# A change to a kernel

A Trainium2 kernel in raw Bass. Each change is traced through the code before it is run; then its result is given, and at the end why.

## The inputs

From the reference program:

~~~python
kernel_name = 'mk_decoder_preln_d1_seqx_r4_4d487b'
~~~

The reference program's inputs, by name, type and shape:

~~~text
x: float32 [8, 256, 256]
ctx_1024: float32 [8, 256, 256]
itok_SxS2_0_2016: int32 [256, 256]
L0_attn_Wq: float32 [256, 256]
L0_attn_Wk: float32 [256, 256]
L0_attn_Wv: float32 [256, 256]
L0_attn_Wo: float32 [256, 256]
L0_attn_gw: float32 [1, 16]
L0_attn_sw: float32 [1, 16]
L0_xattn_igate_w: float32 [8, 768]
L0_xattn_igate_b: float32 [8]
L0_xattn_fgate_w: float32 [8, 768]
L0_xattn_fgate_b: float32 [8]
L0_xattn_rpe: float32 [2017, 256]
L0_xattn_ln_w: float32 [256]
L0_xattn_ln_b: float32 [256]
L0_ffn_rn_g: float32 [256]
L0_ffn_rn_b: float32 [256]
L0_ffn_router_w: float32 [8, 256]
L0_ffn_router_b: float32 [8]
L0_ffn_ln_g: float32 [8, 256]
L0_ffn_ln_b: float32 [8, 256]
L0_ffn_w1: float32 [8, 256, 1024]
L0_ffn_b1: float32 [8, 1024]
L0_ffn_w2: float32 [8, 1024, 256]
L0_ffn_b2: float32 [8, 256]
~~~

## The kernel

This version passes the check below. Parts that the changes do not touch are left out, as marked.

~~~python
from contextlib import ExitStack
import numpy as np
import concourse.bass as bass
from concourse import mybir
from concourse.bass import ds
F32 = mybir.dt.float32
I32 = mybir.dt.int32
U32 = mybir.dt.uint32
ALU = mybir.AluOpType
ACT = mybir.ActivationFunctionType
AX = mybir.AxisListType.X
P = 128
B, S, D = 8, 256, 256
# ... lines 14 to 16 left out
E, I = 8, 1024
# ... lines 18 to 22 left out
C_ID, C_TRI, C_TRIREV, C_ONE, C_BLK = 0, 128, 256, 384, 512
# ... lines 24 to 27 left out
NT = 2 * B * S // P + E * (P - 1) // P
# ... lines 29 to 89 left out
def build(nc, x_d, ctx_d, ctxr_d, idx_d, cst_d, wqT_d, wkT_d, wvT_d, woT_d, wk_d, gw_d, sw_d, wg_d, gb_d,
          rpe_d, lnw_d, lnb_d, rng_d, rnb_d, rw_d, rb_d, lg_d, lb_d, w1_d, b1_d, w2_d, b2_d, out_d):
    ctx = ExitStack()
    with ctx:
# ... lines 94 to 116 left out
        ones = cst[:, C_ONE:C_ONE + P]
# ... lines 118 to 137 left out
        pswide = ctx.enter_context(nc.psum_tensor("ps", [P, 8 * 512], F32))
        psum = [pswide[:, k * 512:(k + 1) * 512] for k in range(8)]
        slots = sb("slots", [P, 2 * T], I32)
        tile_e = sb("tile_e", [P, NT], I32)
# ... lines 142 to 155 left out
        def bank(k, *shape):
            n = int(np.prod(shape))
            a = psum[k][:, 0:n]
            if len(shape) == 1:
                return a
            names = [f"d{j}" for j in range(len(shape))]
            return a.rearrange(f"p ({' '.join(names)}) -> p {' '.join(names)}", **dict(zip(names, shape)))
# ... lines 163 to 360 left out
        def tokens_tensor(pe):
# ... lines 362 to 377 left out
            def turn(dst, src, done):
# ... lines 379 to 381 left out
                mm.then_inc(done, 1)
# ... lines 383 to 407 left out
            def feature(b, o, w, done):
# ... lines 409 to 412 left out
                mm.then_inc(done, 1)
# ... lines 414 to 430 left out
            def cum(b):
# ... lines 432 to 435 left out
                pe.matmul(o[:, 1], ones, lgg[b % 2][:, 0:1, :].to_broadcast([P, NRC, HA]), start=False, stop=True) \
# ... lines 437 to 571 left out
        def tokens_scalar(act):
# ... lines 573 to 579 left out
            def inv_std(out, var, ready, n, done):
                act.wait_ge(ready, n)
                link(nc.scalar.activation(out, var, ACT.Ln, bias=eps_ap[:, 0:1]))
                nc.scalar.activation(out, out, ACT.Exp, scale=-0.5).then_inc(done, 1)
            def copy(out, src, full, n, done):
                act.wait_ge(full, n)
                nc.scalar.activation(out, src, ACT.Copy).then_inc(done, 1)
# ... lines 587 to 665 left out
        def tokens_vector(dve):
# ... lines 667 to 676 left out
            def stats(b, st, mv, done):
# ... lines 678 to 684 left out
                ins.then_inc(done, 1)
            def norm(b, dst, mv, rstd, ready, done):
                dve.wait_ge(ready, b + 1)
                for c in range(2):
                    ins = nc.vector.tensor_scalar(dst[:, c, :], X[:, 2 * b + c, :], mv[:, c, 0:1], rstd[:, c:c + 1],
                                                  ALU.subtract, ALU.mult)
                ins.then_inc(done, 1)
            def attended(b):
                dve.wait_ge(gct_r, b + 1)
                dve.wait_ge(av_d, NU * (b + 1))
                nc.vector.scalar_tensor_tensor(att, gcT, 1e-6, bank(4, KC, S), ALU.add, ALU.mult) \
                    .then_inc(att_r, 1)
            def masked(b, n):
# ... lines 698 to 702 left out
                nc.vector.tensor_tensor(am[n % 2], s, tri.unsqueeze(1).unsqueeze(1).to_broadcast([P, 4, 2, P]),
                                        ALU.mult).then_inc(am_r, 1)
            def residual(b):
                dve.wait_ge(out_full, b + 1)
                xt = X[:, 2 * b:2 * b + 2, :]
                nc.vector.tensor_tensor(xt, bank(6, 2, D), xt, ALU.add).then_inc(x1_r, 1)
                dve.wait_ge(x1_r, b + 1)
                stats(b, st2, mv2, mv2_r)
            def sigmoids(b):
                u = b % 2
                dve.wait_ge(eg_r, b + 1)
                link(nc.vector.tensor_scalar(eg[u], eg[u], 1.0, None, ALU.add))
                link(nc.vector.reciprocal(eg[u], eg[u]))
                nc.vector.tensor_scalar(coef[u], eg[u][:, :, 0:HA], 1e-6, None, ALU.max).then_inc(g_r, 1)
            def gated_values(b):
                u = b % 2
                dve.wait_ge(lg_r, b + 1)
                link(nc.vector.tensor_tensor(coef[u], vx[u][:, :, D + HA:D + 2 * HA], eg[u][:, :, HA:2 * HA], ALU.mult))
                dve.wait_ge(gc_r, b + 1)
                link(nc.vector.tensor_scalar(eg[u][:, :, 0:HA], gc[u], 1e-6, None, ALU.add))
                link(nc.vector.reciprocal(eg[u][:, :, 0:HA], eg[u][:, :, 0:HA]))
                link(nc.vector.tensor_tensor(coef[u], coef[u], eg[u][:, :, 0:HA], ALU.mult))
                if b >= 1:
                    dve.wait_ge(av_d, NU * b)
                for c in range(2):
                    ins = nc.vector.tensor_tensor(packed(v2[c]),
                                                  vx[u][:, c, 0:D].rearrange("p (a s e) -> p a s e", s=2, e=DA),
                                                  coef[u][:, c, :].rearrange("p (a s) -> p a s", s=2).unsqueeze(3)
                                                  .to_broadcast([P, HA // 2, 2, DA]), ALU.mult)
                ins.then_inc(vp_r, 1)
            def state(b):
                dve.wait_ge(st_full, b + 1)
                nc.vector.tensor_tensor(sm, bank(7, KC, P), blkm.unsqueeze(1).to_broadcast([P, KC, P]), ALU.mult) \
                    .then_inc(sm_r, 1)
            def gates(b):
                dve.wait_ge(gate_full, b + 1)
                for c in range(2):
                    o = GT[:, c, :, :, b:b + 1].rearrange("p g h o -> p (g h) o")
                    ins = nc.vector.tensor_tensor(o, bank(5 if b < B - 1 else 3, 2, NRG, 2 * HX)[:, c, 0, :].unsqueeze(2), gbias.unsqueeze(2), ALU.add)
                ins.then_inc(gate_r, 1)
            def add_lnb(b):
                dve.wait_ge(xn2_r, b + 1)
                xt = X[:, 2 * b:2 * b + 2, :]
                nc.vector.tensor_tensor(xt, xt, lnbb.unsqueeze(1).to_broadcast([P, 2, D]), ALU.add).then_inc(x_fin, 1)
            def first_queries(j, b0, b1):
                for out, src in query_sides(0, j):
                    n = out.shape[1]
                    ins = nc.vector.tensor_tensor(out[:, :, :, b0:b1], src[:, :, b0:b1].unsqueeze(2).to_broadcast([P, n, XC, b1 - b0]),
                                                  hm32.unsqueeze(1).unsqueeze(3).to_broadcast([P, n, XC, b1 - b0]), ALU.mult)
                return ins
            def clamp(out, src, full, n, done):
                dve.wait_ge(full, n)
                nc.vector.tensor_scalar(out, src, -30.0, 30.0, ALU.max, ALU.min).then_inc(done, 1)
# ... lines 756 to 762 left out
            nc.vector.tensor_scalar(swb, hm16, swc, None, ALU.mult).then_inc(w_ready, 1)
            dve.wait_ge(ch_v, 1)
            for k in range(KC):
                nc.vector.tensor_scalar(wvx[:, k, D + k * HC:D + (k + 1) * HC], hm16, gwc, None, ALU.mult)
# ... lines 767 to 769 left out
            nc.vector.tensor_tensor(wg6[:, 2:4, :], wg6[:, 2:4, :], wg6[:, 4:6, :], ALU.add).then_inc(w_ready, 1)
# ... lines 771 to 821 left out
        R = HX * B
        r_t, r_l, r_F, r_a = [E1[0:R, k * S:(k + 1) * S] for k in range(4)]
        r_ml, r_M = U[0:R, KH_W:KH_W + S], U[0:R, KH_W + S:KH_W + 2 * S]
        r_rev, r_one = U[0:R, KH_W + 2 * S:KH_W + 2 * S + P], ones[0:R, 0:1].to_broadcast([R, S])
# ... lines 826 to 1013 left out
        def mlstm_gpsimd(pool):
# ... lines 1015 to 1021 left out
            def weighted(b):
                pool.wait_ge(hn_r, b + 1)
                h = hn[b % 2].rearrange("p c h d -> p c (h d)")
                nc.gpsimd.tensor_tensor(h, h, lnwb.unsqueeze(1).to_broadcast([P, 2, D]), ALU.mult).then_inc(w_r, 1)
            def residual(b):
# ... lines 1027 to 1029 left out
                nc.gpsimd.tensor_tensor(xt, xt, h, ALU.add).then_inc(x2_r, 1)
            def router_weights():
                for k in range(KC):
                    nc.gpsimd.tensor_scalar(rnbb[:, k, :], ones, rnbc[:, k:k + 1], None, ALU.mult)
                    ins = nc.gpsimd.tensor_scalar(rwp[:, k, :], rwT[:, k, :], rngc[:, k:k + 1], None, ALU.mult)
                ins.then_inc(f_w, 1)
            def third_rows():
# ... lines 1037 to 1039 left out
                for c in range(2):
                    ins = nc.gpsimd.tensor_scalar(hid[b][:, c, :], X[:, 2 * b + c, :], fmv[b][:, c, 0:1],
                                                  frs[b][:, c:c + 1], ALU.subtract, ALU.mult)
# ... lines 1043 to 1053 left out
            nc.gpsimd.tensor_scalar(lnwb, lnwb, 1.0, None, ALU.add).then_inc(w_one, 1)
# ... lines 1055 to 1282 left out
        def mlstm_vector(dve):
            link = Chain(dve, m_ch)
            def add(u):
# ... lines 1286 to 1291 left out
                nc.vector.tensor_tensor(tt[u % 2][:, :, 0:S].rearrange("p h (a s) -> p h a s", a=2),
                                        s[:, :, 0:S].rearrange("p h (a s) -> p h a s", a=2),
                                        KHf[:, :, hs4, b, 1:PITCH].rearrange("p a h s -> p h a s"), ALU.add)
                nc.vector.tensor_tensor(tt[u % 2][:, :, S:S + P], s[:, :, S:S + P], KHf[:, 0, hs4, b, P - 1::-1], ALU.add) \
                    .then_inc(add_r, 1)
            def weigh(u):
                dve.wait_ge(add_r, u + 1)
                dve.wait_ge(D_r, u + 1)
                nc.vector.tensor_tensor(Dm[u % ND], tt[u % 2], Dm[u % ND], ALU.mult).then_inc(c_r, 1)
            def spread(b):
# ... lines 1302 to 1305 left out
                link(nc.vector.tensor_reduce(out=var[u].rearrange("p c h -> p (c h)"),
                                             in_=sq.rearrange("p c h d -> p (c h) d"), op=ALU.add, axis=AX))
                nc.vector.scalar_tensor_tensor(var[u], var[u], 1.0 / DX, nrm[u], ALU.mult, ALU.add).then_inc(var_r, 1)
            def scale(b):
# ... lines 1310 to 1313 left out
                nc.vector.tensor_tensor(hn[u], hs[u][:, :, :, 0:DX], inv[u].unsqueeze(3).to_broadcast([P, 2, HX, DX]),
                                        ALU.mult).then_inc(hn_r, 1)
# ... lines 1316 to 1331 left out
            def hidden_rows(b):
                dve.wait_ge(frs_r, b + 1)
                for c in range(2):
                    ins = nc.vector.tensor_scalar(hid[b][:, c, :], X[:, 2 * b + c, :], fmv[b][:, c, 0:1],
                                                  frs[b][:, c:c + 1], ALU.subtract, ALU.mult)
                ins.then_inc(hid_r, 1)
            def add_bias(b):
                dve.wait_ge(lg_full, b + 1)
                nc.vector.tensor_tensor(LG[:, 2 * b:2 * b + 2, :], bank(7 - b % 2, 2, NRP, E)[:, :, 0, :],
                                        rbb.unsqueeze(1).to_broadcast([P, 2, E]), ALU.add).then_inc(lg_cp, 1)
# ... lines 1342 to 1344 left out
            for u in range(NUNIT):
                add(u)
# ... lines 1347 to 1366 left out
            nc.vector.tensor_tensor(rbb, bank(6, E), rbb, ALU.add).then_inc(f_rs, 1)
# ... lines 1368 to 1387 left out
        def experts():
            cl = Carve(PET[:, :, :].rearrange("p a b -> p (a b)"), kept)
            posh = QT[:, :, :, :].rearrange("p j b (i n) -> p b j i n", n=P)
            open_, start, rounded, drop = cw(NT, E), cw(E + 1), cw(E), cw(E)
            tile_f = cw(NT)
            b1c = [cw(I // P) for _ in range(2)]
            tok_f, wgt = cw(NT), cw(NT)
            slot_1, tile_h, pos = cw(2 * T), cw(2 * T), cw(2 * T)
            top, at_e = cl(T, E), cl(T, E).bitcast(U32)
            OH, hit = cl(2, T, E), cl(2, T, E)
            picked, ahead = cl(E, T + 1), cl(E, T + 1)
            slot_of = cl(E, T)
            M2, PR, row_v = cl(T), cl(T), cl(2, 2 * T)
            val, pair_w = row_v[:, 0], row_v[:, 1]
            total = cl(E)
            pool_pad = cw(8)
            f_ch, f_df, f_ex, f_pk, f_ps = sem("f_ch"), sem("f_df"), sem("f_ex"), sem("f_pk"), sem("f_ps")
            in_tile, wts_r, pos_r, filled_full, tok_r = (
                sem("in_tile"), sem("wts_r"), sem("pos_r"), sem("filled_full"), sem("tok_r"))
            b2_ld = sem("b2_ld")
            pos_ok, pos_a, f_abs = sem("pos_ok"), sem("pos_a"), sem("f_abs")
            opened = sem("opened")
            NI = I // P
            cg = Carve(RING, 22 * D)
            z_in = [cg(D) for _ in range(2)]
            hT = [cg(KC, P) for _ in range(2)]
            gel = [cg(NI, P) for _ in range(2)]
            ysb = [cg(D) for _ in range(2)]
            b2bc = cg(E, D)
            NPL = 3
            load = RING[:, 0:NPL * 2 * T * NT].rearrange("p (a k n) -> p a k n", a=NPL, n=NT)
            w1c = [QT[:, u].rearrange("p b s -> p (b s)").rearrange("p (k c n) -> p k c n", k=KC, n=P) for u in range(2)]
            tok, tokg = slots[:, 0:2], slots[:, 2:4]
            Z_full, h_r, w1_v, w1_a, U_full, gel_r, Y_full, y_r, put, tokg_r = counters = [
                sem(n) for n in ("Z_full", "h_r", "w1_v", "w1_a", "U_full", "gel_r", "Y_full", "y_r", "put", "tokg_r")]
            z_ld, y_b, scat = sems("z_ld"), sem("y_b"), sem("scat")
            NPOS = 4
            on_scalar = (2, 3, 6, 7)
            def done(m):
                return m + 3
            def each_tile(eng, step, ahead=0):
                pairs = (NT - 3) // 2
                with eng.Fori(0, pairs) as i:
                    for u in range(2):
                        step(2 * i + u, u, i)
                for n in range(2 * pairs, NT):
                    step(n, n % 2, n // 2)
            def live(n):
                return not isinstance(n, int) or n < NT
            def one(n):
                return ds(n, 1)
            def w1_of(e, k):
                return w1s[:, k, :, one(e)].rearrange("p c o n -> p c (o n)")
            def experts_sync(sp):
                sp.wait_ge(z_st[0], 16 * (B // 2))
                sp.wait_ge(z_st[1], 16 * (B // 2 + 1))
                sp.dma_start(out_d[0:B * S].rearrange("(t p) d -> p t d", p=P), X[:, :, :]).then_inc(f_st, 16)
                sp.dma_start(out_d[B * S:B * S + P], X[:, 0]).then_inc(f_st, 16)
                sp.wait_ge(Z_full, done(1))
                sp.dma_start(b2bc.rearrange("p e d -> p (e d)"), b2_d.rearrange("e d -> (e d)").partition_broadcast(P)) \
                    .then_inc(b2_ld, 16)
                sp.wait_ge(w1_ld, 16 * (3 + 2 * E))
                sp.wait_ge(w2_ld, 16 * E)
                sp.wait_ge(b2_ld, 16)
                sp.wait_ge(f_st, 32)
                sp.wait_ge(scat, 16 * NT)
            def experts_gpsimd(pool):
                def fetch(u):
                    pool.indirect_dma_start(out=z_in[u], out_offset=None, in_=z_dram,
                                            in_offset=bass.IndirectOffsetOnAxis(ap=tokg[:, u:u + 1], axis=0)) \
                        .then_inc(z_ld[u], 16)
                pool.wait_ge(z_st[0], 16 * (B // 2))
                pool.wait_ge(z_st[1], 16 * (B // 2 + 1))
                pool.wait_ge(tok_r, 1)
                fetch(0)
                fetch(1)
                pool.wait_ge(tokg_r, 3)
                fetch(0)
                pool.wait_ge(f_st, 32)
                def step(n, u, i):
                    if live(n + 3):
# ... lines 1469 to 1482 stand in the diff
                    for _ in range(n):
                        pe.matmul(bank(3, 512), ident, X[:, 0:2, :].rearrange("p t d -> p (t d)"), start=True, stop=True)
                pe.matmul(bank(2, 2, NT), ident, cst[:, C_PAD:C_PAD + 2].unsqueeze(2).to_broadcast([P, 2, NT]), start=True, stop=False)
                pe.wait_ge(f_pk, 1)
                pe.matmul(bank(0, E, T), tri, picked[:, :, 1:T + 1], start=True, stop=False)
                pe.wait_ge(f_pk, 2)
                pe.matmul(bank(1, E), ones, total, start=True, stop=True).then_inc(f_ps, 1)
                pe.wait_ge(f_pk, 3)
                pe.matmul(bank(0, E, T), ones, ahead[:, :, 0:T], start=False, stop=True).then_inc(f_ps, 1)
                keep_going(3)
                for k in range(2 * T):
                    c = k // NPOS
                    if k % NPOS == 0:
                        pe.wait_ge(wts_r, c + 1)
                        if c in on_scalar:
                            pe.wait_ge(pos_a, on_scalar.index(c) + 1)
                        else:
                            pe.wait_ge(pos_r, len([i for i in range(c) if i not in on_scalar]) + 1)
                    mm = pe.matmul(bank(2, 2, NT), posh[:, c, k // 2 % 2, k % 2, :], load[:, 1:NPL, k, :],
                                   start=False, stop=(k == 2 * T - 1))
                mm.then_inc(filled_full, 1)
                keep_going(6)
                def turn_z(n, u, i):
                    pe.wait_ge(z_ld[u], 16 * (i + 1))
                    pe.wait_ge(h_r, done(n - 1))
                    for k in range(KC):
                        mm = pe.transpose(bank(0, 2, KC, P)[:, u, k], z_in[u][:, k * P:(k + 1) * P], ident)
                    mm.then_inc(Z_full, 1)
                def up(n, u, i):
                    pe.wait_ge(w1_v, done(n))
                    pe.wait_ge(w1_a, done(n))
                    pe.wait_ge(h_r, done(n))
                    pe.wait_ge(gel_r, done(n - 2))
                    for c in range(NI):
                        for k in range(KC):
                            mm = pe.matmul(bank(1 + 2 * u + c // 4, 4, P)[:, c % 4], w1c[u][:, k, c],
                                           hT[u][:, k, :], start=(k == 0), stop=(k == KC - 1))
# ... lines 1520 to 1526 stand in the diff
                                       start=(c == 0), stop=(c == NI - 1))
                    mm.then_inc(Y_full, 1)
                turn_z(0, 0, 0)
                keep_going(1)
                turn_z(1, 1, 0)
                up(0, 0, 0)
                pe.wait_ge(w2_ld, 16 * E)
                def step(n, u, i):
                    e = pe.value_load(tile_e[0:1, one(n)], min_val=0, max_val=E - 1)
                    if live(n + 1):
                        up(n + 1, 1 - u, i + u)
                    if live(n + 2):
                        turn_z(n + 2, u, i + 1)
                    down(n, u, i, e)
                each_tile(pe, step)
            def experts_scalar(act):
                act.wait_ge(f_df, 1)
                nc.scalar.activation(M2, M2, ACT.Exp).then_inc(f_ex, 1)
                act.wait_ge(z_st[0], 16 * (B // 2))
                act.wait_ge(pos_ok, 1)
                for h, c in enumerate(on_scalar):
                    if c == on_scalar[2]:
                        act.wait_ge(z_st[1], 16 * (B // 2 + 1))
                    for i in range(NPOS):
                        k = c * NPOS + i
                        ins = nc.scalar.activation(posh[:, c, i // 2, i % 2], in_tile_at, ACT.Abs, scale=-1.0, bias=pos[:, k:k + 1])
                    ins.then_inc(f_abs, 1)
                    act.wait_ge(f_abs, h + 1)
                    at = QT[:, :, c, :]
                    nc.scalar.activation(at, at, ACT.Relu, scale=-1.0, bias=ones[:, 0:1]).then_inc(pos_a, 1)
                def weights(n, u, i):
                    e = act.value_load(tile_e[0:1, one(n)], min_val=0, max_val=E - 1)
                    act.wait_ge(U_full, done(n - 2))
                    nc.scalar.activation(w1c[u][:, 1], w1_of(e, 1), ACT.Copy) \
                        .then_inc(w1_a, 1)
                act.preload_act_table(ACT.Gelu)
                act.wait_ge(w1_ld, 16 * (3 + 2 * E))
                act.wait_ge(tok_r, 1)
                weights(0, 0, 0)
                weights(1, 1, 0)
                def step(n, u, i):
                    act.wait_ge(U_full, done(n))
                    act.wait_ge(Y_full, done(n - 2))
                    for c in range(NI):
                        ins = nc.scalar.activation(gel[u][:, c, :], bank(1 + 2 * u + c // 4, 4, P)[:, c % 4], ACT.Gelu,
                                                   bias=b1c[u][:, c:c + 1])
                    ins.then_inc(gel_r, 1)
                    if live(n + 2):
                        weights(n + 2, u, i + 1)
                each_tile(act, step)
            def experts_vector(dve, add_bias):
                link = Chain(dve, f_ch)
                iota = cst[:, C_IOTA:C_IOTA + E].unsqueeze(1).unsqueeze(1)
                def top_two(b0, b1):
                    dve.wait_ge(lg_cp, b1)
                    for t in range(2 * b0, 2 * b1):
                        ins = nc.vector.max(top[:, t], LG[:, t])
                    link(ins)
                    for t in range(2 * b0, 2 * b1):
                        ins = nc.vector.max_index(at_e[:, t], top[:, t], LG[:, t])
                    return ins
                def one_hot_experts(t0, t1):
                    n = t1 - t0
                    return nc.vector.tensor_tensor(OH[:, :, t0:t1], iota.to_broadcast([P, 2, n, E]),
                                                   at_e[:, t0:t1, 0:2].rearrange("p t k -> p k t").unsqueeze(3)
                                                   .to_broadcast([P, 2, n, E]), ALU.is_equal)
                def pick(t0, t1):
                    return nc.vector.tensor_tensor(picked[:, :, t0 + 1:t1 + 1].rearrange("p e t -> p t e"),
                                                   OH[:, 0, t0:t1], OH[:, 1, t0:t1], ALU.add)
                nc.vector.memset(picked[:, :, 0:1], 0.0)
                nc.vector.memset(start[:, 0:1], 0.0)
                nc.vector.memset(drop, -HIGH)
                top_two(0, 2)
                add_bias(4)
                top_two(2, 4)
                add_bias(5)
                top_two(4, 6)
                add_bias(6)
                link(top_two(6, 7))
                link(one_hot_experts(0, T - 2))
                add_bias(7)
                pick(0, T - 2)
# ... lines 1609 to 1612 left out
                nc.vector.tensor_reduce(out=total, in_=picked[:, :, 1:T + 1], op=ALU.add, axis=AX).then_inc(f_pk, 1)
                nc.vector.tensor_tensor_scan(ahead.rearrange("p e t -> p (e t)"), cst[:, C_RESET:C_RESET + E * (T + 1)],
                                             picked.rearrange("p e t -> p (e t)"), 0.0, ALU.mult, ALU.add).then_inc(f_pk, 1)
                nc.vector.tensor_tensor(M2, top[:, :, 1], top[:, :, 0], ALU.subtract).then_inc(f_df, 1)
                dve.wait_ge(f_ps, 1)
                link(nc.vector.tensor_scalar(rounded, bank(1, E), (P - 1) / 2, HIGH, ALU.add, ALU.add))
                nc.vector.tensor_tensor_scan(start[:, 1:E + 1], drop, rounded, 0.0, ALU.add, ALU.add).then_inc(in_tile, 1)
                dve.wait_ge(f_ex, 1)
                nc.vector.tensor_scalar(PR, M2, 1.0, None, ALU.add).then_inc(f_ex, 1)
                dve.wait_ge(in_tile, 1)
                dve.wait_ge(f_ps, 2)
                link(nc.vector.tensor_tensor(slot_of, bank(0, E, T), start[:, 0:E].unsqueeze(2).to_broadcast([P, E, T]), ALU.add))
                nc.vector.tensor_tensor(hit, OH, slot_of.rearrange("p e t -> p t e").unsqueeze(1).to_broadcast([P, 2, T, E]),
                                        ALU.mult).then_inc(in_tile, 1)
# ... lines 1627 to 1629 left out
                link(nc.vector.tensor_reduce(out=slot_1.rearrange("p (k t) -> p k t", k=2), in_=hit, op=ALU.add, axis=AX))
                nc.vector.tensor_scalar(tile_h, slot_1, -(P + 1) / 2, HIGH, ALU.add, ALU.add).then_inc(in_tile, 1)
                dve.wait_ge(f_ex, 3)
                nc.vector.tensor_tensor(pair_w[:, T:2 * T], M2, pair_w[:, 0:T], ALU.mult).then_inc(f_ex, 1)
                dve.wait_ge(in_tile, 3)
                def of(c, n=1):
                    return slice(c * NPOS, (c + n) * NPOS)
                def open_tiles(c, n=1):
                    nc.vector.tensor_tensor(load[:, 0, of(c, n)], first_high.unsqueeze(1).to_broadcast([P, n * NPOS, NT]),
                                            tile_h[:, of(c, n)].unsqueeze(2).to_broadcast([P, n * NPOS, NT]), ALU.is_equal) \
                        .then_inc(opened, 1)
                def planes(c, n=1):
                    nc.vector.tensor_tensor(load[:, 1:NPL, of(c, n)], load[:, 0:1, of(c, n)].to_broadcast([P, 2, n * NPOS, NT]),
                                            row_v[:, :, of(c, n)].unsqueeze(3).to_broadcast([P, 2, n * NPOS, NT]), ALU.mult) \
                        .then_inc(wts_r, n)
                def one_hot(c):
                    nc.vector.tensor_tensor(posh[:, c], in_tile_at.unsqueeze(1).unsqueeze(1).to_broadcast([P, 2, 2, P]),
                                            pos[:, of(c)].rearrange("p (j i) -> p j i", j=2).unsqueeze(3).to_broadcast([P, 2, 2, P]),
                                            ALU.is_equal).then_inc(pos_r, 1)
                nc.vector.scalar_tensor_tensor(pos, tile_h, HIGH, slot_1, ALU.subtract, ALU.subtract).then_inc(pos_ok, 1)
                open_tiles(0)
                dve.wait_ge(pos_ok, 1)
                nc.vector.tensor_tensor(val, tok_id, pos, ALU.add).then_inc(pos_ok, 1)
                dve.wait_ge(z_st[0], 16 * (B // 2))
                one_hot(0)
                dve.wait_ge(f_ex, 4)
                dve.wait_ge(pos_ok, 2)
                dve.wait_ge(opened, 1)
                planes(0)
                open_tiles(1)
                one_hot(1)
                dve.wait_ge(opened, 2)
                planes(1)
                open_tiles(2, 2)
                dve.wait_ge(opened, 3)
                planes(2, 2)
                open_tiles(4)
                dve.wait_ge(z_st[1], 16 * (B // 2 + 1))
                one_hot(4)
                dve.wait_ge(opened, 4)
                planes(4)
                open_tiles(5)
                one_hot(5)
                dve.wait_ge(opened, 5)
                planes(5)
                open_tiles(6, 2)
                dve.wait_ge(opened, 6)
                planes(6, 2)
                link(nc.vector.tensor_tensor(open_, start[:, 1:E + 1].unsqueeze(1).to_broadcast([P, NT, E]),
                                             first_slot.unsqueeze(2).to_broadcast([P, NT, E]), ALU.is_le))
                link(nc.vector.tensor_reduce(out=tile_f, in_=open_, op=ALU.add, axis=AX))
                link(nc.vector.tensor_scalar(tile_e[:, :], tile_f, float(E - 1), None, ALU.min))
                dve.wait_ge(filled_full, 1)
                found = bank(2, 2, NT)
                nc.vector.tensor_copy(tokg, found[:, 0, 0:2]).then_inc(tok_r, 1)
                nc.vector.tensor_copy(tok_f, found[:, 0])
                link(nc.vector.tensor_copy(wgt, found[:, 1]))
                def weights(n, u, i):
                    e = dve.value_load(tile_e[0:1, one(n)], min_val=0, max_val=E - 1)
                    dve.wait_ge(U_full, done(n - 2))
                    nc.vector.tensor_scalar(w1c[u][:, 0], w1_of(e, 0), 1.0, None,
                                            ALU.mult)
                    dve.wait_ge(gel_r, done(n - 2))
                    nc.vector.tensor_scalar(b1c[u], b1s[:, one(e), :].rearrange("p o n -> p (o n)"), 1.0, None,
                                            ALU.mult).then_inc(w1_v, 1)
                def hidden(n, u, i):
                    e = dve.value_load(tile_e[0:1, one(n)], min_val=0, max_val=E - 1)
                    dve.wait_ge(Z_full, done(n))
                    dve.wait_ge(U_full, done(n - 2))
                    for k in range(KC):
                        ins = nc.vector.tensor_scalar(hT[u][:, k, :], bank(0, 2, KC, P)[:, u, k],
                                                      lgs[:, one(e), k], lbs[:, one(e), k], ALU.mult, ALU.add)
                    ins.then_inc(h_r, 1)
                def fetch_index(n, u):
                    nc.vector.tensor_scalar(tokg[:, u:u + 1], tok_f[:, one(n)], 0.0, None, ALU.add).then_inc(tokg_r, 1)
                dve.wait_ge(w1_ld, 16 * (3 + 2 * E))
                for n in range(2):
                    weights(n, n, 0)
                for n in range(2):
                    hidden(n, n, 0)
                fetch_index(2, 0)
                dve.wait_ge(b2_ld, 16)
                def step(n, u, i):
                    if live(n + 2):
                        weights(n + 2, u, i + 1)
                        hidden(n + 2, u, i + 1)
# ... lines 1716 to 1728 stand in the diff
        with nc.Block(no_gpsimd_drain=True) as block:
            @block.sync
            def _(sp):
                tokens_sync(sp)
                sp.wait_ge(r_M_r, 1)
                sp.dma_start(m_dram, r_M).then_inc(r_dma, 16)
                sp.wait_ge(turned, (NFIRST - 1) // 2 + 1)
                sp.dma_start(X[:, 0:NKEPT, :], kept_dram).then_inc(x_ld, 16)
                sp.wait_ge(r_dma, 16)
                mlstm_sync(sp)
                experts_sync(sp)
            @block.gpsimd
            def _(pool):
                rest = tokens_gpsimd(pool)
                for i, n in enumerate(rest):
                    evenly = NTURNED + 1 + i * (NPAIR - LEAD - NTURNED) // len(rest)
                    if n < NFIRST:
                        pool.wait_ge(x_st, 16 * ((n - NFULL) // 2 + 1))
                        pool.wait_ge(turned, min(evenly, n // 2 - LEAD))
                    else:
                        pool.wait_ge(turned, max(last_in(n) // 2 + 1, min(evenly, n // 2 - LEAD)))
                    gather(pool, n)
                mlstm_gpsimd(pool)
                experts_gpsimd(pool)
            @block.tensor
            def _(pe):
                tokens_tensor(pe)
                def products(q):
                    pe.wait_ge(pet_r[q % 2], q // 2 + 1)
                    g = 2 * q // GRP
                    if 2 * q % GRP == 0 and g >= 2:
                        pe.wait_ge(kh_cp[g % 2], g // 2 - (1 if g >= NMIX + 2 and g % 2 == 0 else 0))
                    pet = PET[:, q % NPT, :].rearrange("p (n j m) -> p n j m", n=2, j=KC)
                    for n in tiles(q):
                        k = piece_of(n)
                        if n == piece_start(k):
                            pe.wait_ge(q_v, k + 1)
                            pe.wait_ge(q_a, k + 1)
                        for j in range(KC):
                            if n >= P:
                                r = min(4, GRP - n % GRP)
                                o = single(g)[:, j * XC * B:(j + 1) * XC * B, n % GRP:n % GRP + r].rearrange("p x n -> p n x")
                                rhs = QB[(k - NPA) % 2][:, n - piece_start(k), j].rearrange("p h b -> p (h b)") \
                                    .unsqueeze(1).to_broadcast([P, r, XC * B])
                            else:
                                r = min(2, GRP - n % GRP)
                                o = mixed(g)[:, j, :, :, n % GRP:n % GRP + r].rearrange("p t x n -> p n t x")
                                rhs = QA[:, n % (NQP * QP), j].rearrange("p t h b -> p t (h b)").unsqueeze(1) \
                                    .to_broadcast([P, r, 2, XC * B])
                            mm = pe.matmul(o, pet[:, n % 2, j, :], rhs, start=True, stop=True, skip_group_check=True)
                    if q in MARKS:
                        mm.then_inc(prod, 1)
                products(0)
                pe.wait_ge(gate_r, B)
                for g in range(2):
                    for c in range(2):
                        mm = pe.transpose(bank(3, 2, 2, P)[0:R, g, c, :], GT[:, c, g].rearrange("p h b -> p (h b)"), ident)
                mm.then_inc(r_full, 1)
                for p in range(1, NTURNED - TLEAD):
                    products(p)
                for q in range(NTURNED, NPAIR + TLEAD):
                    products(q - TLEAD)
                    if q < NPAIR:
                        turn_pair(pe, q)
                    if q == NPAIR:
                        mlstm_tensor(pe, "turned")
                    if q == Q_TURN:
                        pe.wait_ge(r_am, 1)
                        o = bank(3, 4, R)
                        pe.transpose(o[:, 0], r_a[:, 0:P], ident[0:R, 0:R])
                        pe.transpose(o[:, 1], r_rev, ident[0:R, 0:R]).then_inc(r_tt, 1)
                        pe.transpose(o[:, 2], r_ml[:, 0:P], ident[0:R, 0:R])
                        pe.transpose(o[:, 3], r_ml[:, P:S], ident[0:R, 0:R]).then_inc(r_tt, 1)
                mlstm_tensor(pe)
                experts_tensor(pe)
            @block.scalar
            def _(act):
                tokens_scalar(act)
                def query_part(k, part):
                    if part == 0:
# ... lines 1809 to 1817 left out
                def log_sigmoid():
# ... lines 1819 to 1824 left out
                    nc.scalar.activation(r_l, r_l, ACT.Ln, bias=ones[0:R, 0:1]).then_inc(r_ln, 1)
# ... lines 1826 to 1861 left out
            def _(dve):
                tokens_vector(dve)
                def query_part(k, part):
# ... lines 1865 to 1874 left out
                    ins = nc.vector.tensor_tensor(out[:, at], src[:, at].unsqueeze(2).to_broadcast([P, w, XC, B]),
                                                  hm32.unsqueeze(1).unsqueeze(3).to_broadcast([P, w, XC, B]), ALU.mult)
# ... lines 1877 to 1890 left out
                for q in range(NAHEAD, 4 * NGRP + LAG + 1):
# ... lines 1892 to 1895 left out
                    if q == Q_CHAIN:
# ... lines 1897 to 1899 left out
                        link(nc.vector.tensor_tensor_scan(r_F, r_one, r_t, 0.0, ALU.mult, ALU.add))
# ... lines 1901 to 1903 left out
                        nc.vector.tensor_tensor(r_ml, r_F, r_M, ALU.add)
# ... lines 1905 to 1942 left out
~~~

## The check

Each version is built for the chip and then run in the instruction-level simulator with its race detector on. The run must end, and the outputs must be finite and agree with the reference within bounds. A version can fail by a data race, a semaphore race, a deadlock, NaN or inf, wrong values, a read of memory that it has not written, or a refusal by the build. The simulator fills memory that was never written with NaN and refuses most reads of bytes that still belong to an earlier tile.

## Change 1, to the kernel above

~~~diff
--- before.py
+++ after.py
@@ -1469,14 +1469,17 @@
                         pool.wait_ge(tokg_r, n + 4)
                         nc.gpsimd.tensor_tensor(pool_pad[:, 4 + u:5 + u], ones[:, 0:1], ones[:, 1:2], ALU.mult)
                         fetch(1 - u)
+                    if not live(n + 1):
+                        pool.wait_ge(scat, 16 * n)
                     pool.wait_ge(y_r, done(n))
                     nc.gpsimd.tensor_tensor(pool_pad[:, 2 * u:2 * u + 1], ones[:, 0:1], ones[:, 1:2], ALU.mult)
                     pool.indirect_dma_start(out=out_d, out_offset=bass.IndirectOffsetOnAxis(ap=tok[:, u:u + 1], axis=0),
                                             in_=ysb[u], in_offset=None, bounds_check=B * S + P - 1, oob_is_err=True,
                                             compute_op=ALU.add).then_inc(scat, 16)
-                    pool.wait_ge(scat, 16 * (n + 1))
-                    nc.gpsimd.tensor_tensor(pool_pad[:, 2 * u + 1:2 * u + 2], ones[:, 0:1], ones[:, 1:2], ALU.mult) \
-                        .then_inc(put, 1)
+                    if live(n + 2):
+                        pool.wait_ge(scat, 16 * (n + 1))
+                        nc.gpsimd.tensor_tensor(pool_pad[:, 2 * u + 1:2 * u + 2], ones[:, 0:1], ones[:, 1:2], ALU.mult) \
+                            .then_inc(put, 1)
                 each_tile(pool, step)
             def experts_tensor(pe):
                 def keep_going(n):
@@ -1520,7 +1523,7 @@
                     mm.then_inc(U_full, 1)
                 def down(n, u, i, e):
                     pe.wait_ge(gel_r, done(n))
-                    pe.wait_ge(y_r, done(n - 1))
+                    pe.wait_ge(y_r, done(n - 2))
                     for c in range(NI):
                         mm = pe.matmul(bank(7, 2, D)[:, u], gel[u][:, c, :],
                                        w2s[:, one(e), c, :].rearrange("p o n -> p (o n)"),
@@ -1716,13 +1719,14 @@
                     if live(n + 3):
                         fetch_index(n + 3, 1 - u)
                     e = dve.value_load(tile_e[0:1, one(n)], min_val=0, max_val=E - 1)
-                    dve.wait_ge(put, done(n - 1))
+                    dve.wait_ge(put, done(n - 2))
                     nc.vector.tensor_scalar(tok[:, u:u + 1], tok_f[:, one(n)], 0.0, None, ALU.add)
+                    nc.vector.tensor_scalar(ysb[u], b2bc[:, one(e), :].rearrange("p o n -> p (o n)"), wgt[:, one(n)], None,
+                                            ALU.mult).then_inc(y_b, 1)
                     dve.wait_ge(Y_full, done(n))
-                    nc.vector.tensor_tensor(ysb[u], bank(7, 2, D)[:, u], b2bc[:, one(e), :].rearrange("p o n -> p (o n)"),
-                                            ALU.add).then_inc(y_b, 1)
                     dve.wait_ge(y_b, n + 1)
-                    nc.vector.tensor_scalar(ysb[u], ysb[u], wgt[:, one(n)], None, ALU.mult).then_inc(y_r, 1)
+                    nc.vector.scalar_tensor_tensor(ysb[u], bank(7, 2, D)[:, u], wgt[:, one(n)], ysb[u], ALU.mult, ALU.add) \
+                        .then_inc(y_r, 1)
                 each_tile(dve, step)
             return counters, (experts_sync, experts_gpsimd, experts_tensor, experts_scalar, experts_vector)
         counters, (experts_sync, experts_gpsimd, experts_tensor, experts_scalar, experts_vector) = experts()
~~~

### Trace

1. The diff, in order.
 - `experts_gpsimd` step: adds `pool.wait_ge(scat, 16 * n)` when `n+1` is not live. The wait on `scat` for `16 * (n + 1)` and the `put` increment now run only when `live(n + 2)`.
 - `down` on TensorE: the wait on `y_r` goes from `done(n - 1)` to `done(n - 2)`. It guards bank 7, half u.
 - `experts_vector` step: the wait on `put` goes from `done(n - 1)` to `done(n - 2)`. `ysb[u]` is first written as b2 times weight (increments `y_b`), then `scalar_tensor_tensor` reads bank 7 half u, multiplies by `wgt` and adds `ysb[u]` (increments `y_r`).

2. Counts. NT = 2·8·256/128 + 8·127//128 = 32 + 7 = 39. `pairs` = 18, so the loop runs n = 0..35 and the tail is 36, 37, 38. `done(m)` = m+3, so after tile m the counter should read m+3. That implies a start value of 2 for the ten `counters`; the presetting lines are left out, but the waits `done(-1)` = 2 of the passing code need it.

3. Does `put` reach every waited value? Inside the loop `live` is always true, so tiles 0..35 increment, and 36 does too because 38 < 39. Tiles 37 and 38 do not. The final value is 2 + 37 = 39. The vector waits are n+1: 1 at n=0, 2 at n=1, 3 at n=2 (after tile 0), 38 at n=37, 39 at n=38. All are reached.

4. Are two accumulating scatters ever in flight together? The Trainium skill's DMA page warns that accumulates on the same bytes lose updates unless the later waits for the earlier semaphore. Tiles 0..36 each wait for `16 * (n + 1)` before the next step. Tile 37 is issued with 16·37 already seen. Tile 38 has `live(39)` false, so it first waits for 16·38, which needs all of scatter 37. Never two in flight, and no shared-semaphore fill-in. The sync queue ends on `16 * NT`, which closes the last one.

5. `tok[:, u]` and `ysb[u]`: can tile n overwrite what scatter n-2 still reads? The vector waits for `put` at n+1, sent by Pool after `scat` ≥ 16·(n-1), that is after scatter n-2 landed. Both `tok` and the early `ysb` write stand after this wait. At n=37 it is `put` 38, from tile 35; at n=38 it is 39, from tile 36. Ordered.

6. The write then read of `ysb[u]` on VectorE: the pre-multiply increments `y_b`, and `dve.wait_ge(y_b, n + 1)` stands before the second instruction. `y_b` is not in `counters`, and gets one increment a tile, so n+1 is exact. `b2bc` is guarded by `dve.wait_ge(b2_ld, 16)` before the loop; `wgt` was linked earlier.

7. Value and legality. Old: (Y + b2)·w. New: Y·w + b2·w, equal up to rounding. `scalar_tensor_tensor` has one PSUM tensor (bank 7), an SBUF [P,1] scalar `wgt[:, one(n)]` and an SBUF tensor `ysb[u]`, all from partition 0. Only one tensor input comes from PSUM, so this is legal.

8. Deadlock? Tile n on VectorE needs Y_full(n); TensorE's `down(n)` needs gel(n) and y_r(n-2); Pool needs y_r(n); scatter n-2 feeds `put`. Every edge points to an earlier tile or an earlier stage. `up(n+1)` needs hidden(n+1), made in vector step n-1 before its `Y_full` wait. No cycle.

9. Bank 7. `bank(7, 2, D)` is 2·256 = 512 fp32 = 2 KiB: both halves are one PSUM bank, all 128 partitions. Same-half reuse: `down(n)` waits for y_r(n-2), so half u has been read. `start=True` clears the written bits of the whole bank, but group n-1 was finished earlier in TensorE order, so its sum stands.

10. Is the read of the other half ordered against `down(n)`? The vector reads half 1-u for tile n-1 and then increments `y_r` to n+2 = `done(n-1)`. The old wait asked exactly that; the new one asks n+1. Candidates for another edge:
 - `gel_r, done(n)`: ScalarE waits for U_full(n) and Y_full(n-2) only. No vector read of n-1.
 - `up(n+1)`: w1_v, w1_a and h_r at `done(n+1)`. VectorE sends its two in step n-1 through `weights` and `hidden`, before the bank 7 read of that step; `w1_a` depends on U_full(n-1). `gel_r` done(n-1) does not help.
 - `turn_z(n+2)`: h_r done(n+1), the same, and `z_ld`. That fetch is issued by Pool at the top of step n-1, before its `pool.wait_ge(y_r, done(n - 1))`.
 None closes it. Example n=1: `down(1)` waits for y_r ≥ 2, the start value, while VectorE may still be reading bank 7 half 0 of tile 0, released by Y_full = 3.

11. Does the distance in time rescue it? After `down(n-1)`, TensorE still runs `up(n+1)`, 16 matmuls, and two transposes in the loop, so the read would often finish first. In the tail at n=38 neither `up` nor `turn_z` stands between: `live(39)` and `live(40)` are false. `down(38)` follows `down(37)` directly once gel(38) is ready, and gel(38) may be ready already, because `up(38)` ran before `down(37)`. So TensorE writes half 0 just as Y_full(37) releases the vector read of half 1. The Trainium skill's PSUM page says a TensorE write and a VectorE read of one bank and quadrant collide even at disjoint columns, and asks for guards by bank. `turn_z`, whose two halves share bank 0, still waits for `h_r` `done(n - 1)`.

12. Weighing. Values, `put`, the scatters and `ysb` all hold. The one open place is bank 7: TensorE's `down(n)` against VectorE's `scalar_tensor_tensor` of tile n-1, first unordered at n=1 and close to certain overlap at n=38. The forecast is a PSUM bank conflict, reported as a data race. What remains uncertain is whether the detector counts disjoint columns of one bank.

Verdict before the run: it fails with a data race (chance of passing: 30 in 100).

### Result

The version failed with a data race.

~~~text
PsumBankConflict: PSUM bank conflict (core 0): PE WRITE(ps) and the earlier DVE READ(ps) both use PSUM bank 7, partitions 0-31, and nothing orders them: the earlier instruction is DVE instruction #690 and engine PE is only synchronized with DVE instructions through #687.
Prior Instruction I-7963 : DVE TensorScalarPtr wait:S[y_b]>=R[DVE_tmp_7936] out=[dt.float32@G_set+19456:[[22016, 128], [1, 256]]] in=[dt.float32@ps_set+3584:[[4096, 128], [1, 256]], dt.float32@U_set:R[DVE_tmp_7959][[17536, 128], [1, 1]], dt.float32@G_set+19456:[[22016, 128], [1, 256]]] op0=AluOpType.mult reverse0=False op1=AluOpType.add reverse1=False apply_transpose=False is_tensor_scalar_addr=False is_scalar_tensor_tensor=True is_tensor_tensor_scan=False negate_second_output=False  update:S[y_r]++1
Current Instruction I-4968 :  PE Matmult out=[dt.float32@ps_set+3840:[[4096, 128], [1, 256]]] in=[dt.float32@G_set:R[PE_tmp_4966][[22016, 128], [1, 256]], dt.float32@G_set+18432:[[22016, 128], [1, 128]]] start_tensor_calc=True stop_tensor_calc=False tile_size=(128, 128) tile_position=(0, 0) 
~~~

## Trying a fix

Step 10 found this: DVE #690 reads `ps_set+3584`, half 0 of bank 7; PE writes `ps_set+3840`, half 1. PE's knowledge ends at #687. The repair must keep the looser `y_r` wait safe: banks 6 and 7, one per `u`, separate adjacent tiles.

~~~diff
--- before.py
+++ after.py
@@ -1526,5 +1526,5 @@
                     pe.wait_ge(y_r, done(n - 2))
                     for c in range(NI):
-                        mm = pe.matmul(bank(7, 2, D)[:, u], gel[u][:, c, :],
+                        mm = pe.matmul(bank(6 + u, D), gel[u][:, c, :],
                                        w2s[:, one(e), c, :].rearrange("p o n -> p (o n)"),
                                        start=(c == 0), stop=(c == NI - 1))
@@ -1726,5 +1726,5 @@
                     dve.wait_ge(Y_full, done(n))
                     dve.wait_ge(y_b, n + 1)
-                    nc.vector.scalar_tensor_tensor(ysb[u], bank(7, 2, D)[:, u], wgt[:, one(n)], ysb[u], ALU.mult, ALU.add) \
+                    nc.vector.scalar_tensor_tensor(ysb[u], bank(6 + u, D), wgt[:, one(n)], ysb[u], ALU.mult, ALU.add) \
                         .then_inc(y_r, 1)
                 each_tile(dve, step)
~~~

`down(n)` now shares its bank only with tile n-2, whose read `y_r` at `done(n - 2)` covers. The expert stage's tile loop prints uses of banks 0 to 4 besides, so bank 6 is free there. Its earlier VectorE readers, such as `add_bias(7)`, precede the `w1_v` increments, and ScalarE's precede `gel_r`; TensorE waits for both. The remaining risk is a fault hidden behind the first, in the tail or in `put`; steps 3 to 6 make that small. Chance of passing: 90 in 100.

The patched version failed with a data race.

~~~text
RaceCondition: Single-core race (core 0)
WRITE(U) without proper synchronization with prior op WRITE(U) which is Pool instruction #323, but this WRITE is only synchronized with Pool instructions through #319.
Prior Instruction I-1549 :  PL TensorTensor wait:S[tokg_r]>=R[Pool_tmp_1546] out=[dt.float32@U_set+17466:[[17536, 128], [1, 1]]] in=[dt.float32@cst_set+384:[[1166, 128], [1, 1]], dt.float32@cst_set+385:[[1166, 128], [1, 1]]] op=AluOpType.mult 
Current Instruction I-1549 :  PL TensorTensor wait:S[tokg_r]>=R[Pool_tmp_1546] out=[dt.float32@U_set+17466:[[17536, 128], [1, 1]]] in=[dt.float32@cst_set+384:[[1166, 128], [1, 1]], dt.float32@cst_set+385:[[1166, 128], [1, 1]]] op=AluOpType.mult 
~~~

### A second try, on top of the first

The PSUM fault is gone; another one that it hid now shows. Pool's `TensorTensor` that waits on `tokg_r` writes `pool_pad[:, 4 + u:5 + u]` again, over Pool #323, the same instruction two tiles earlier, with Pool known only through #319. Step n waits for `tokg_r` n + 4, sent by VectorE step n before its `put` wait. VectorE's last `put` wait is in step n-1: formerly `done(n - 2)`, reaching the pad of tile n-2, now `done(n - 3)`, ending one tile short. Pool itself can wait for its earlier pad. The pads at `2 * u` and `2 * u + 1` stand after `y_r` `done(n)`, behind `put` `done(n - 2)`. A `put` wait before the `tokg_r` pad keeps VectorE's looser wait.

~~~diff
--- before.py
+++ after.py
@@ -1467,4 +1467,5 @@
                 def step(n, u, i):
                     if live(n + 3):
+                        pool.wait_ge(put, done(n - 1))
                         pool.wait_ge(tokg_r, n + 4)
                         nc.gpsimd.tensor_tensor(pool_pad[:, 4 + u:5 + u], ones[:, 0:1], ones[:, 1:2], ALU.mult)
~~~

At step n Pool has itself issued the `put` increment of tile n-1, so n + 2 is reached and exact; at n=0 it is the start value 2. That increment follows both the pad of tile n-2 and every earlier one. The wait runs only for n up to 35, so the missing increments of tiles 37 and 38 cannot block it. The residual risk is the left-out presetting of `put`, or another order that the old waits supplied. Chance of passing: 88 in 100.

The patched version passed the check.

The run confirms the two patches together. The bank change without the `put` wait was the first try, which failed on the pads; the `put` wait was not run without the bank change, and no chip ran the version. Separate banks cure the bank conflict and keep the looser `y_r` wait; the `put` wait orders Pool's repeated writes, which mainly answers the detector. That bank 6 has no open use from an earlier stage rests partly on left-out lines. `done(n - 1)` also covers tile n-1's pad, where tile n-2's was needed. The first forecast leaned on steps 3 to 6, which never treat `pool_pad`. The start value 2 remains a guess at left-out lines.

## Why change 1 failed

The Trainium skill's PSUM page decides the first fault: guard by bank × quadrant, even at disjoint columns. The wait for `y_r` at `done(n - 1)` did that. On a chip an overlap raises `PSUM_COLLISION` and mostly spoils the read.

For the second, Pool's queue order did not satisfy the detector for two writes of one address; a completed wait or an explicit drain has to stand between. The old `put` wait gave it through VectorE. Those two writes put the same product into the same partitions, and no printed line reads it, so harm on a chip is unlikely.

The trace in hindsight. The forecast was right about the bank. Step 10 decided it and holds, as does its example at n=1. The counts in steps 2 and 3 agree with a recount: NT = 39, and `put` ends at 39.

The result settles step 12's doubt: the detector does count disjoint columns of one bank. Step 12's claim that bank 7 is the one open place is refuted by the second run. Steps 3 to 5 follow `put` to the data that VectorE overwrites, `tok` and `ysb`, but not back to Pool, whose own `pool_pad` writes had leaned on the same wait through `tokg_r`.

Step 11's near-certain overlap at n=38 is a timing guess that no run tested; the reported pair has the other parity. The start value 2 in step 2 rests on left-out presetting lines. The patched version passed with both waits of the change still at `done(n - 2)`.

To carry over. When a wait between double-buffered halves is relaxed from the previous tile to the one before it, check whether both halves lie in one PSUM bank and share a quadrant. If they do, look for another edge that orders the other engine's read of the neighbouring half before the write. Then follow the relaxed wait onward through every later semaphore, back to the engine that sends it: its own scratch writes may have been ordered by it too.
